# A change to a kernel

A Trainium2 kernel in raw Bass. Each change is traced through the code before it is run; then its result is given, and at the end why.

## The inputs

From the reference program:

~~~python
kernel_name = 'mk_seq_preln_d2_jaxref_r4_0e266a'
~~~

The reference program's inputs, by name, type and shape:

~~~text
L0_attn_x: float32 [1, 4096, 256]
L0_attn_Wk: float32 [64, 256]
L0_attn_Wv: float32 [64, 256]
L0_attn_Wq: float32 [64, 256]
L0_attn_fast_alpha: float32 []
L0_attn_slow_alpha: float32 []
L0_attn_nm_w1: float32 [128, 64]
L0_attn_nm_b1: float32 [128]
L0_attn_nm_w2: float32 [64, 128]
L0_attn_nm_b2: float32 [64]
L0_attn_ir_w1: float32 [64, 256]
L0_attn_ir_b1: float32 [64]
L0_attn_ir_w2: float32 [1, 64]
L0_attn_ir_b2: float32 [1]
L0_attn_pw: float32 [3, 256]
L0_attn_Wo: float32 [256, 64]
L0_attn_norm_w: float32 [64]
L0_ffn_w_router: float32 [256, 8]
L0_ffn_w1: float32 [8, 256, 1024]
L0_ffn_b1: float32 [8, 1024]
L0_ffn_w2: float32 [8, 1024, 256]
L0_ffn_b2: float32 [8, 256]
L1_attn_time_decay: float32 [256]
L1_attn_time_first: float32 [256]
L1_attn_W_tm: float32 [256, 768]
L1_attn_g1: float32 [256]
L1_attn_b1: float32 [256]
L1_attn_tmk: float32 [1, 1, 256]
L1_attn_tmv: float32 [1, 1, 256]
L1_attn_tmr: float32 [1, 1, 256]
L1_attn_W_cm: float32 [256, 1024]
L1_attn_W_cp: float32 [1024, 256]
L1_attn_g2: float32 [256]
L1_attn_b2: float32 [256]
L1_attn_cmk: float32 [1, 1, 256]
L1_attn_cmr: float32 [1, 1, 256]
L1_ffn_w1_w: float32 [1024, 256]
L1_ffn_w1_s: float32 [1024]
L1_ffn_w2_w: float32 [1024, 256]
L1_ffn_w2_s: float32 [1024]
L1_ffn_h1_w: float32 [1024, 1024]
L1_ffn_h1_s: float32 [1024]
L1_ffn_h2_w: float32 [1024, 1024]
L1_ffn_h2_s: float32 [1024]
L1_ffn_w3_w: float32 [256, 1024]
L1_ffn_w3_s: float32 [256]
~~~

## The kernel

This version passes the check below. Parts that the changes do not touch are left out, as marked.

~~~python
import math
import concourse.bass as bass
from concourse import mybir
from contextlib import ExitStack
S, D, DS, HID, NE = 4096, 256, 64, 1024, 8
CH = 128
NC = S // CH
KT = D // 128
BT = 512
NB = S // BT
CPB = BT // CH
PJ = 3 * DS + 3
LOGIT = 0.8472978603872034
SQUARES = 5
LEVELS = SQUARES + 3
# ... lines 16 to 51 left out
def build(nc, A):
# ... lines 53 to 56 left out
    with ctx:
# ... lines 58 to 90 left out
        ident = sb("ident", [128, 128])
# ... lines 92 to 113 left out
        LG = sb("LG", [128, NC, NE], to=pz)
# ... lines 115 to 134 left out
        maskL = sb("maskL", [128, 2, 2, 128], to=pa)
# ... lines 136 to 140 left out
        blam = sb("blam", [128, 2], to=pa)
        alC = sb("alC", [128, 2], to=pa)
        state = sb("state", [128, 2, DS], to=pa)
        st2f = st2[:, :, :].rearrange("p k d -> p (k d)")
        KQT = st1[:, :, :].rearrange("p k n -> p (k n)").rearrange("p (a b c n) -> p a b c n", a=2, b=2, c=4)
        KQ = st2f[:, 0:1024].rearrange("p (a b c n) -> p a b c n", a=2, b=2, c=4)
        Z = sb("partial_sums", [128, 2, 2, 2, DS], to=pa)
        X = st2f[:, 1024:2048].rearrange("p (a b c d n) -> p a b c d n", a=2, b=2, c=2, d=2)
        KR = sb("KR", [128, 2, 2, 2, DS], to=pa)
# ... lines 150 to 155 stand in the diff
        big = sb("big", [128, NC, DS], to=pa)
        ot, ts, vsq = (big[:, n * CPB:(n + 1) * CPB, :] for n in range(3))
        oT2 = big[:, 3 * CPB:4 * CPB, :].rearrange("p (q c) d -> p q (c d)", q=2)
        aN, bN = (big[0:DS, n * CPB:(n + 2) * CPB, :].rearrange("p c d -> p (c d)") for n in (4, 6))
        nsT = sb("nsT", [128, 2, BT], to=pa)
        lg2 = sb("lg2", [128, CPB, NE], to=pa)
        pick = sb("pick", [128, CPB, NE], to=pa)
        mask = sb("mask", [128, CPB, NE], to=pa)
        rkoh = sb("rkoh", [128, CPB, 2, NE], to=pa)
# ... lines 165 to 170 left out
        over = Z[:, 0, 0, :, :].rearrange("p m (e t) -> p (m e) t", t=16)
# ... lines 172 to 175 left out
        B = [bank(f"bank{i}") for i in range(8)]
# ... lines 177 to 192 left out
        g_ps, l_rdy = sem1("gram_in_psum"), sem1("L_ready")
        sq_ps, sq_cp = sem1("square_in_psum"), sem1("square_taken")
        ap_ps, ap_rdy = sem1("LX_in_psum"), sem1("X_ready")
# ... lines 196 to 220 left out
        x_rdy, lq_rdy, mk_cp = sem1("right_side_ready"), sem1("decayed_q_ready"), sem1("decay_rows_ready")
        mk_rdy, mk_ps, mk_out = sem1("masks_ready"), sem1("mask_transposes_in_psum"), sem1("masks_taken")
        half = [slice(m * DS, (m + 1) * DS) for m in range(2)]
# ... lines 224 to 269 left out
        TURNS = NC // 2
# ... lines 271 to 285 left out
        def _(pool):
            go = Steps(pool, p_st)
            go(nc.gpsimd.memset(ident[:, :], 0.0))
            nc.gpsimd.memset(one_m[:, :], 1.0)
            go(nc.gpsimd.memset(tri[:, :], 1.0))
            go(nc.gpsimd.affine_select(out=ident[:, :], in_=ident[:, :], compare_op=ALU.not_equal, fill=1.0,
# ... lines 292 to 348 left out
        def _(dve):
# ... lines 350 to 367 left out
            def z_rows(b):
                for c in range(b * CPB, (b + 1) * CPB):
                    last = V.tensor_scalar(Z1[:, c, 0:D], x_tok[:, c, :], mv[:, c, 0:1], small[:, RSTD, c:c + 1],
                                           ALU.subtract, ALU.mult)
# ... lines 372 to 375 left out
            for m in range(2):
# ... lines 377 to 379 left out
                go(V.tensor_tensor_scan(pw_s[:, m, 1:129], al.broadcast_to([128, 128]), ident[:, :], 0.0,
# ... lines 381 to 383 left out
                V.tensor_scalar(maskL[:, m, 1, :], pw_s[:, m, 0:128], beta[:, m:m + 1], None,
# ... lines 385 to 393 left out
            for m in range(2):
                V.tensor_copy(maskL[:, m, 0, :], B[4][:, m * 128:(m + 1) * 128])
                V.tensor_copy(lamr[half[m], :], B[6][half[m], 128 * (m + 1):128 * (m + 2)]).then_inc(mk_cp, 1)
# ... lines 397 to 414 left out
            def key_sums(b):
                dve.wait_ge(kq2_rdy, b + 1)
                V.tensor_reduce(small[:, RK, blk(b)], big[:, 0:CPB, :], AX.X, ALU.add)
                V.tensor_reduce(small[:, RQ, blk(b)], big[:, CPB:2 * CPB, :], AX.X, ALU.add).then_inc(kq2_out, 1)
                dve.wait_ge(pj_out, 2 * b + 2)
                go(V.tensor_tensor(big[:, 2 * CPB:3 * CPB, :], PR[:, blk(b), pj(0)], PR[:, blk(b), pj(2 * DS)], ALU.mult))
                go(V.tensor_reduce(small[:, QKD, blk(b)], big[:, 2 * CPB:3 * CPB, :], AX.X, ALU.add))
# ... lines 422 to 429 left out
            def share_differences():
                go(V.tensor_tensor(small[:, T2, :], PR[:, :, PJ - 3], PR[:, :, PJ - 2], ALU.max))
                go(V.tensor_tensor(small[:, T2, :], small[:, T2, :], PR[:, :, PJ - 1], ALU.max))
                for n in range(3):
                    last = V.tensor_tensor(small[:, P0 + n, :], PR[:, :, PJ - 3 + n], small[:, T2, :], ALU.subtract)
# ... lines 435 to 450 left out
            for i in range(NB):
# ... lines 452 to 470 left out
                    go(V.memset(state[:, :, :], 0.0))
                if i < 2:
                    for b in (4 + 2 * i, 5 + 2 * i):
                        ln_stats(blk(b))
                if i == 1:
                    variances_of(groups[3])
                if 1 <= i < NB - 1:
                    key_sums(i - 1)
                if i == EARLY // CPB:
# ... lines 480 to 504 stand in the diff
                V.tensor_tensor(Wb[:, j, :].rearrange("p (m n) -> p m n", m=2), X[:, p, j, 0, :, :],
                                B[6][:, 256:384].rearrange("p (m n) -> p m n", m=2), ALU.subtract).then_inc(w_rdy, 1)
            def next_state(t, j):
                c = t * 2 + j
                dve.wait_ge(pp_ps, c + 1)
                for m in range(2):
                    last = V.scalar_tensor_tensor(state[half[m], m, :], state[half[m], m, :], alC[half[m], m:m + 1],
                                                  B[6][half[m], 384 + m * DS:384 + (m + 1) * DS], ALU.mult, ALU.add)
                last.then_inc(f_rdy, 1)
            def partial_outputs(t, j):
                c = t * 2 + j
                k_, v_ = PR[:, c, pj(0)], PR[:, c, pj(DS)]
                by = lambda s_: small[:, s_, c:c + 1]
# ... lines 518 to 524 left out
            def rest_of_outputs(t, j):
                c = t * 2 + j
                k_ = PR[:, c, pj(0)]
                by = lambda s_: small[:, s_, c:c + 1]
# ... lines 529 to 542 left out
            def neuron_gates(b):
                dve.wait_ge(vq_rdy, b + 1)
                go(V.tensor_reduce(small[:, UN, blk(b)], vsq, AX.X, ALU.add))
# ... lines 546 to 550 left out
            def neurons(b):
                q = b % 2
                first = 0.0 if b == 0 else nsT[0:DS, 1 - q, BT - 1:BT]
                V.tensor_tensor_scan(nsT[0:DS, q, :], aN, bN, first, ALU.mult, ALU.add).then_inc(ns_rdy, 1)
# ... lines 555 to 565 left out
            def mean_squares(b):
                dve.wait_ge(os_rdy, b + 1)
                go(V.tensor_reduce(small[:, RO, blk(b)], ts, AX.X, ALU.add))
# ... lines 569 to 595 left out
            bc = lambda a: a.rearrange("p (c o) -> p c o", o=1).broadcast_to([128, CPB, NE])
# ... lines 597 to 601 left out
            def choose(b, n):
                src, m_ = ((LG[:, blk(b), :], M1), (lg2[:, :, :], M2))[n]
                which = (Z1[:, blk(b), WHO], small[:, UN, blk(b)])[n]
                go(V.tensor_reduce(small[:, m_, blk(b)], src, AX.X, ALU.max))
                if n == 1:
                    V.tensor_tensor(ge[:, GS], small[:, M2, blk(b)], small[:, M1, blk(b)], ALU.subtract).then_inc(ge_rdy, 1)
                go(V.tensor_tensor(pick[:, :, :], src, bc(small[:, m_, blk(b)]), ALU.is_equal))
                go(V.scalar_tensor_tensor(pick[:, :, :], pick[:, :, :], -64.0, iota8[:, :, :], ALU.mult, ALU.add))
                go(V.tensor_reduce(which, pick[:, :, :], AX.X, ALU.min))
                go(V.tensor_tensor(OH[:, blk(b), n, :], pick[:, :, :], bc(which), ALU.is_equal))
                if n == 0:
                    V.tensor_tensor(three(ge[:, GA]), src, bc(small[:, M1, blk(b)]), ALU.subtract)
# ... lines 614 to 622 left out
            def gates(b):
                dve.wait_ge(ge_d, b + 1)
                go(V.tensor_reduce(ge[:, GD], three(ge[:, GA]), AX.X, ALU.add))
                go(V.reciprocal(ge[:, GF], ge[:, GD]))
                go(V.tensor_tensor(Z1[:, blk(b), GL], ge[:, GF], ge[:, GS], ALU.mult))
                go(V.tensor_tensor(Z1[:, blk(b), DG], ge[:, GF], Z1[:, blk(b), GL], ALU.subtract))
            def take_ranks(b):
                dve.wait_ge(rk_ps, b + 1)
                rank = B[bank_of(b, "ranks")][:, 64:64 + CPB * NE].rearrange("p (c o e) -> p c o e", o=1, e=NE).broadcast_to([128, CPB, 2, NE])
                V.tensor_tensor(rkoh[:, :, :, :], OH[:, blk(b), :, :], rank, ALU.mult).then_inc(rk_tk, 1)
            def places(b):
                dve.wait_ge(rk_tk, b + 1)
                go(V.tensor_reduce(SF[:, blk(b), :], rkoh[:, :, :, :], AX.X, ALU.add))
# ... lines 636 to 640 left out
            def turn(u):
                t, p, deltas, head, tail = u, u % 2, u < TURNS, u + 1 < TURNS, 1 <= u <= TURNS
                if deltas:
# ... lines 644 to 652 left out
                if deltas:
# ... lines 654 to 658 left out
                if tail:
# ... lines 660 to 664 left out
                if deltas:
# ... lines 666 to 668 left out
                if tail:
                    next_state(t - 1, 0)
                    partial_outputs(t - 1, 0)
                if deltas:
# ... lines 673 to 675 left out
                if tail:
# ... lines 677 to 680 left out
                if deltas:
                    apply(t, p, 4)
                if tail:
# ... lines 684 to 686 left out
                if deltas:
                    apply(t, p, 5)
                if tail:
# ... lines 690 to 693 left out
                if deltas:
# ... lines 695 to 699 left out
                if deltas:
                    apply(t, p, 7)
                if tail and head:
                    partial_outputs(t - 1, 1)
                    rest_of_outputs(t - 1, 1)
                if deltas:
                    dve.wait_ge(ap_rdy, (t + 1) * (2 * LEVELS))
# ... lines 707 to 758 left out
            wide = cnt8[:, 0, :].rearrange("p (e o) -> p e o", o=1).broadcast_to([128, NE, S // TT])
            go(V.tensor_tensor(over[:, :, :], wide,
                               thr[:, :].rearrange("p (o t) -> p o t", o=1).broadcast_to([128, NE, S // TT]), ALU.is_gt))
            go(V.tensor_reduce(cnt8[:, 3, :], over[:, :, :], AX.X, ALU.add))
# ... lines 763 to 768 left out
        def _(act):
            A_ = nc.scalar
            act.dma_start(scal[:, :], A["scalars"].rearrange("(o n) -> o n", o=1).broadcast_to([128, 3])).then_inc(ld_s, 16)
# ... lines 772 to 803 left out
            def prepare(t, p, j):
                c = t * 2 + j
                if t >= 2:
                    act.wait_ge(kqt_ps, c - 3)
                    act.wait_ge(x_rdy, c - 3)
                act.wait_ge(nk_rdy, 1 if c < EARLY else 2)
                by = lambda s_: small[:, s_, c:c + 1]
                A_.activation(KQ[:, p, j, 0, :], PR[:, c, pj(0)], ACT.Copy, scale=by(RK))
                A_.activation(KQ[:, p, j, 2:4, :], PR[:, c, pj(2 * DS)].rearrange("p (o d) -> p o d", o=1).broadcast_to([128, 2, DS]),
                              ACT.Copy, scale=by(RQ))
                A_.activation(KQ[:, p, j, 1, :], PR[:, c, pj(0)], ACT.Copy, scale=by(RKU)).then_inc(kq_rdy, 1)
            def right_side(t, p, j):
# ... lines 816 to 819 left out
                for m in range(2):
                    A_.activation(KR[:, p, j, m, :], KQ[:, p, j, m, :], ACT.Copy, scale=rev[:, m:m + 1])
                    A_.activation(X[:, p, j, 1, m, :], KQ[:, p, j, m, :], ACT.Copy, scale=blam[:, m:m + 1])
                A_.activation(X[:, p, j, 0, 0, :], PR[:, c, pj(DS)], ACT.Copy, scale=beta[:, 0:1])
                A_.activation(X[:, p, j, 0, 1, :], PR[:, c, pj(DS)], ACT.Copy, scale=small[:, UB, c:c + 1]).then_inc(x_rdy, 1)
            def transposed(t, p, j, bk=4):
                c = t * 2 + j
                act.wait_ge(kqt_ps, c + 1)
                if t >= 2:
                    act.wait_ge(lq_rdy, c - 3)
                kqt = B[bk][:, 0:384].rearrange("p (a n) -> p a n", a=3)
                A_.activation(KQT[:, p, j, 0:3:2, :], kqt[:, 0:3:2, :], ACT.Copy)
                A_.activation(GR[half[0], j, 0:3:2, :], kqt[half[0], 0:3:2, :], ACT.Copy)
# ... lines 833 to 844 stand in the diff
                              ACT.Copy).then_inc(yt_rdy, 1)
            def v_squares(b):
                act.wait_ge(pp_rdy, b * CPB + (CPB + 1))
                A_.activation(vsq, PR[:, blk(b), pj(DS)], ACT.Square).then_inc(vq_rdy, 1)
            def decays(b):
                act.wait_ge(gc_ps, b + 1)
                if b >= 1:
                    act.wait_ge(ns_rdy, b)
                A_.activation(aN, B[bank_of(b, "gate")][0:DS, :], ACT.Copy, bias=1.0, scale=-0.1).then_inc(gc_rdy, 1)
# ... lines 854 to 886 left out
            def turn(u):
                t, p, deltas, head, tail = u, u % 2, u < TURNS, u + 1 < TURNS, 1 <= u <= TURNS
                if deltas:
# ... lines 890 to 892 left out
                if tail:
# ... lines 894 to 896 left out
                if deltas:
# ... lines 898 to 904 left out
                if deltas:
# ... lines 906 to 909 left out
                if deltas:
                    square(t, p, 3)
                at(u, 1, 5, rows, 1)
                at(u, 0, 6, gate_exponentials)
                if u == 0:
                    act.wait_ge(sq_rdy, 7)
                    A_.activation(small[:, P0:P0 + 3, :], small[:, P0:P0 + 3, :], ACT.Exp).then_inc(sq_done, 1)
                if deltas:
                    square(t, p, 4)
# ... lines 919 to 924 stand in the diff
                at(u, 1, 3, o_squares)
                at(u, 1, 5, columns, 1)
                at(u, 0, 2, v_squares)
                if t + 2 < TURNS:
                    for j in range(2):
                        prepare(t + 2, p, j)
            roots(1, slice(0, CPB))
            roots(2, slice(CPB, 2 * CPB))
            z_columns(0)
# ... lines 934 to 984 left out
        def _(pe):
            T = nc.tensor
            I_ = ident[:, :]
            pe.wait_ge(mk_rdy, 2)
            for m in range(2):
                T.transpose(B[4][:, m * 128:(m + 1) * 128], maskL[:, m, 1, :], I_)
# ... lines 991 to 1018 left out
            def project(b, h):
# ... lines 1020 to 1027 left out
                elif h == 0:
                    pe.wait_ge(ld_c, 16)
                elif b >= 1:
# ... lines 1031 to 1045 left out
            def transposes(t, p, j, bk=4):
                c = t * 2 + j
                pe.wait_ge(kq_rdy, c + 1)
                if c >= 2:
                    pe.wait_ge(l_rdy, c)
                kq_ = KQ[:, p, j, :, :].rearrange("p a d -> p (a d)")
                for a in (0, 2):
                    last = T.transpose(B[bk][:, a * 128:(a + 1) * 128], kq_[:, a * DS:a * DS + 128], I_)
                last.then_inc(kqt_ps, 1)
            def grams(t, p, j, bk=4):
# ... lines 1056 to 1084 stand in the diff
                pe.wait_ge(pp_rdy, t * 2 + 1)
                for j in range(2):
                    last = T.transpose(B[6][:, j * 128:(j + 1) * 128], X[:, p, j, 1, :, :].rearrange("p m d -> p (m d)"), I_)
                last.then_inc(yt_ps, 1)
            both = state[:, :, :].rearrange("p m d -> p (m d)")
            def y_state(t, j):
                c = t * 2 + j
                pe.wait_ge(yt_rdy, t + 1)
                pe.wait_ge(f_rdy, c + 1)
                pe.wait_ge(pp_rdy, c + 1)
                T.matmul(B[6][:, 256:384], YT[:, j, :], both, start=True, stop=True).then_inc(w_ps, 1)
            def predict(t, p, j):
# ... lines 1097 to 1101 left out
                for m in range(2):
                    T.matmul(B[6][:, m * DS:(m + 1) * DS], QM[:, p, j, m, :], w[:, half[m]], start=False, stop=m == 1)
                T.matmul(B[6][:, 384:512], KR[:, p, j, :, :].rearrange("p m d -> p (m d)"), w,
                         start=True, stop=True).then_inc(pp_ps, 1)
            def gate_columns(b):
# ... lines 1107 to 1109 left out
                for j in range(CPB):
                    c = b * CPB + j
                    last = T.transpose(B[bank_of(b, "gate")][:, j * CH:(j + 1) * CH], small[:, NG_, c:c + 1].broadcast_to([128, 128]), I_)
# ... lines 1113 to 1134 left out
            def output(b):
# ... lines 1136 to 1138 left out
                for i in range(2):
                    for n in range(2):
                        last = T.matmul(B[bank_of(b, "out")[i]][:, n * D:(n + 1) * D], oT2[half[i], n, :], woN[half[i], :],
# ... lines 1142 to 1150 left out
            def z1_columns(b, k):
# ... lines 1152 to 1154 left out
                elif k == 1 and b < LAST:
                    pe.wait_ge(z1T_rdy, 2 * b + 1)
                elif 1 <= b < LAST:
                    pe.wait_ge(rk_tk, b)
                for j in range(CPB):
                    last = T.transpose(B[bank_of(b, "z")[k]][:, j * CH:(j + 1) * CH], Z1[:, b * CPB + j, k * 128:(k + 1) * 128], I_)
                last.then_inc(z1_ps, 1)
            def at(u, parity, lag, stage, *args):
                b = block_of(u, parity, lag)
                if b is not None:
                    stage(b, *args)
            def turn(u):
# ... lines 1167 to 1173 stand in the diff
                        elif n == 1:
                            y_state(t - 1, 0)
                        elif n == 2:
                            predict(t - 1, 1 - p, 0)
                        elif n == 4:
                            y_state(t - 1, 1)
                        elif n == 5:
                            predict(t - 1, 1 - p, 1)
                    if head:
# ... lines 1183 to 1194 left out
                    elif n == 2:
                        at(u, 0, 4, output)
                    elif n == 4:
                        at(u, 1, 5, z1_columns, 0)
                        at(u, 1, 3, neuron_back)
                    elif n == 6:
# ... lines 1201 to 1295 left out
        def mm3(out, a, b, first, last):
            nc.tensor.matmul(out, a[0], b[0], start=first, stop=False)
# ... lines 1298 to 1311 left out
        def _(sp):
# ... lines 1313 to 1325 left out
            for e in range(NE):
# ... lines 1327 to 1329 left out
                if e == 0:
                    for n in range(NE):
                        sp.dma_start(b2s[:, n, :], A["b2"][n:n + 1, :].broadcast_to([128, D])).then_inc(b2_ld, 16)
# ... lines 1333 to 1337 left out
                if e == 2:
                    sp.dma_start(wst, A["W_tm"].rearrange("(k p) n -> p k n", p=128)).then_inc(wt_ld, 16)
                    sp.dma_start(tmr_, A["tm"].rearrange("(o n) -> o n", o=1).broadcast_to([128, 3 * D])).then_inc(wt_ld, 16)
# ... lines 1341 to 1377 left out
        def _(pe):
            T = nc.tensor
            pe.sem_inc(xt_ps, 1)
            def rows_T(n):
                pe.wait_ge(xg_ld, n * 16 + 16)
                for k in range(KT):
                    for j in range(2):
                        last = T.transpose(B[4][:, k * TT + j * 128:k * TT + (j + 1) * 128],
                                           xg[:, j, k * 128:(k + 1) * 128], ident[:, :])
# ... lines 1387 to 1421 left out
        def _(act):
# ... lines 1423 to 1461 left out
            nc.scalar.activation(sc8[:, 0:1], ident[:, 0:1], ACT.Copy)
        @block.vector
        def _(dve):
# ... lines 1465 to 1473 left out
            V.tensor_tensor(w1s[0][1][:, :, :], st1[:, :, :], f32(w1s[0][0][:, :, :]), ALU.subtract).then_inc(ew_rdy, 1)
# ... lines 1475 to 1484 left out
            def rows_split(n):
                dve.wait_ge(xt_ps, n + 2)
                V.tensor_copy(raw_g[:, :, :], xg[:, :, D:ZW]).then_inc(rg_tk, 1)
                src = B[4][:, :].rearrange("p (k n) -> p k n", k=KT)
                V.tensor_copy(xT[0][:, :, :], src).then_inc(x_st, 1)
                dve.wait_ge(x_st, n + 1)
                V.tensor_tensor(xT[1][:, :, :], src, f32(xT[0][:, :, :]), ALU.subtract).then_inc(xT_rdy, 1)
# ... lines 1492 to 1503 left out
            def low_part(w, raw, e, wanted, done):
                dve.wait_ge(wh_rdy, wanted)
                hi, lo = w[e % 2]
                V.tensor_tensor(lo[:, :, :], raw[e % 2][:, :, :], f32(hi[:, :, :]), ALU.subtract).then_inc(done, 1)
            def step(e, t, before, start):
# ... lines 1509 to 1511 left out
                for m in range(0, KH, 2):
# ... lines 1513 to 1524 left out
                    V.tensor_tensor(hs[1][:, m:m + 2, :], h32[:, m:m + 2, :], f32(hs[0][:, m:m + 2, :]),
                                    ALU.subtract).then_inc(h_rdy, 1)
# ... lines 1527 to 1532 left out
            V.tensor_tensor(w2s[0][1][:, :, :], st2[:, :, :], f32(w2s[0][0][:, :, :]), ALU.subtract).then_inc(w2_rdy, 1)
# ... lines 1534 to 1544 left out
        wcm = [pw_.enter_context(nc.sbuf_tensor(f"wcm{h}", [128, KT, HID], f32r, side="right")) for h in "hl"]
        wcp = [pw_.enter_context(nc.sbuf_tensor(f"wcp{h}", [128, KH, D], f32r, side="right")) for h in "hl"]
        XN = pw_.enter_context(nc.sbuf_tensor("XN", [128, KT, BT], fp32, side="right"))
        XN0 = [pw_.enter_context(nc.sbuf_tensor(f"XN0{h}", [128, KT, BT], f32r, side="right")) for h in "hl"]
        kx0 = pw_.enter_context(nc.sbuf_tensor("kx0", [128, KT, BT], fp32, side="right"))
# ... lines 1550 to 1660 left out
        def _(dve):
# ... lines 1662 to 1665 left out
            for q_, s_ in ((QMK, TMK), (QMV, TMV), (QMR, TMR), (QCK, CMK), (QCR, CMR)):
                V.tensor_scalar(vec[:, q_, :], vec[:, s_, :], -1.0, 1.0, ALU.mult, ALU.add)
# ... lines 1668 to 1701 left out
            def exponents(b):
# ... lines 1703 to 1705 left out
                for k in range(KT):
                    last = V.tensor_tensor_scan(stt_[:, MX, k, 1:BT + 1], vec[:, W_, k:k + 1].broadcast_to([128, BT]),
                                                K_[:, k, :], stt_[:, MX, k, 0:1], ALU.add, ALU.max)
                go(last)
                for k in range(KT):
                    last = V.scalar_tensor_tensor(D1[:, k, :], stt_[:, MX, k, 0:BT], vec[:, W_, k:k + 1], K_[:, k, :], ALU.add,
                                                  ALU.subtract)
# ... lines 1713 to 1737 left out
            def result(b):
# ... lines 1739 to 1742 left out
                go(V.tensor_tensor(YA, prev(AV), V_, ALU.subtract))
# ... lines 1744 to 1752 left out
            def channel_weights(n):
# ... lines 1754 to 1758 left out
                V.tensor_tensor(lo, cst[n], f32(hi), ALU.subtract).then_inc(cw_rdy, 1)
            one = lambda a: a.rearrange("p (o n) -> p o n", o=1).broadcast_to([128, KT, BT])
            def first_centred():
                dve.wait_ge(mean_ps, 1)
                V.tensor_tensor(IN[:, 0, 0, :, :], IN[:, 0, 0, :, :], one(B[2][:, :]), ALU.subtract).then_inc(xc_rdy, 1)
            def second_centred():
                dve.wait_ge(mean_ps, 2)
                V.tensor_tensor(IN[:, 1, 0, :, :], IN[:, 1, 0, :, :], one(B[0][:, :]), ALU.subtract).then_inc(xc_rdy, 1)
# ... lines 1767 to 1769 left out
            def first_low_part():
                dve.wait_ge(xn_hi, 1)
                V.tensor_tensor(XN0[1][:, :, :], XN[:, :, :], f32(XN0[0][:, :, :]), ALU.subtract).then_inc(xn_rdy, 1)
            dve.wait_ge(wth_rdy, 1)
            for k in range(KT):
                last = V.scalar_tensor_tensor(wtm[1][:, k, :], wst[:, k, :], vec[:, G1, k:k + 1], f32(wtm[0][:, k, :]),
                                              ALU.mult, ALU.subtract)
# ... lines 1777 to 1807 left out
        def _(act):
            A_ = nc.scalar
            def diagonals():
                act.wait_ge(q_rdy, 1)
                for i, q_ in enumerate((QMK, QMV, QMR)):
                    for k in range(KT):
                        last = A_.activation(dg[:, i * KT + k, :], ident[:, :], ACT.Copy, scale=vec[:, q_, k:k + 1])
                last.then_inc(dg_rdy, 1)
            def root_logs(b):
                act.wait_ge(sq_rdy, SQ + b + 1)
                cs = slice(b * CPB, (b + 1) * CPB)
                A_.activation(small[:, VE1:VE2 + 1, cs], small[:, VE1:VE2 + 1, cs], ACT.Ln).then_inc(lr_d, 1)
# ... lines 1820 to 1893 left out
            def logs(b):
                act.wait_ge(sm_rdy, b + 1)
                A_.activation(stt_[:, LS, :, 1:BT + 1], stt_[:, SM, :, 1:BT + 1], ACT.Ln, bias=epsv[:, 0:1]).then_inc(ln_d, 1)
# ... lines 1897 to 1907 left out
            def first_log():
                act.wait_ge(var_ps, 1)
                A_.activation(rs, B[3][:, :], ACT.Ln, bias=epsv[:, 1:2]).then_inc(lnv, 1)
# ... lines 1911 to 1933 left out
            A_.activation(nI[:, :], ident[:, :], ACT.Copy, scale=-1.0)
# ... lines 1935 to 2000 left out
        def _(pe):
            T = nc.tensor
            def transposed(b, a, o):
                for j in range(CPB):
                    pe.wait_ge(tk_rdy, b * CPB + j + 1)
                    for k in range(KT):
                        last = T.matmul(B[o + k][:, j * CH:(j + 1) * CH], tk[:, j, a, k * 128:(k + 1) * 128], ident[:, :],
# ... lines 2008 to 2019 left out
            def plain(b):
                pe.wait_ge(km_out, 3 * b + 3)
                for j in range(CPB):
                    for k in range(KT):
                        last = T.transpose(B[k][:, j * CH:(j + 1) * CH], x_tok[:, chunk(b, j), k * 128:(k + 1) * 128],
                                           ident[:, :])
# ... lines 2026 to 2140 left out
        def mm(exact, out, w, x, first, last, **more):
            if exact:
                nc.tensor.matmul(out, w, x[0], start=first, stop=False, **more)
                return nc.tensor.matmul(out, w, x[1], start=False, stop=last, **more)
            nc.tensor.matmul(out, f32(w), f32(x[0]), start=first, stop=False, **more)
# ... lines 2146 to 2155 left out
        def _(sp):
# ... lines 2157 to 2195 left out
            for b in range(NB):
                if b + 3 < NB:
                    load(b + 3)
                elif b + 3 == NB:
# ... lines 2200 to 2202 left out
                elif b + 2 == NB:
# ... lines 2204 to 2237 left out
        def _(dve):
            V = nc.vector
            go = steps.on(dve)
            one = lambda a: a.rearrange("p (o n) -> p o n", o=1).broadcast_to([128, KT, BT])
            flat = lambda a: a.rearrange("p k n -> p (k n)")
            def centre(b):
                dve.wait_ge(mean_ps, b + 1)
                V.tensor_tensor(IN[:, b % 2, 0, :, :], IN[:, b % 2, 0, :, :], one(B[0][:, :]), ALU.subtract).then_inc(xc_rdy, 1)
# ... lines 2246 to 2248 left out
            def low_x(b):
                dve.wait_ge(xn_hi, b + 1)
                V.tensor_tensor(XNs[1][b % 2][:, :, :], XN[:, :, :], f32(XNs[0][b % 2][:, :, :]), ALU.subtract).then_inc(xn_rdy, 1)
# ... lines 2252 to 2270 left out
            def low(b, i):
                dve.wait_ge(kk_hi, b * PAIRS + i + 1)
                V.tensor_tensor(kh[1][:, 2 * i:2 * i + 2, :], kq[:, i % 2, :, :], f32(kh[0][:, 2 * i:2 * i + 2, :]),
                                ALU.subtract).then_inc(kk_rdy, 1)
# ... lines 2275 to 2315 left out
            V.tensor_tensor(fT[1][:, :, :], IN[:, 0, 0, :, :], f32(fT[0][:, :, :]), ALU.subtract).then_inc(f_rdy2, 1)
            go(V.tensor_scalar(lowb[:, :], lowb[:, :], 0xFFFF, None, ALU.bitwise_and))
            go(V.tensor_reduce(flw[:, 0:1], lowb[:, :], AX.X, ALU.max))
            go(V.tensor_copy(flg[:, 0:1], flw[:, 0:1]))
            dve.wait_ge(lows_rdy, 2 * NB)
            go(V.tensor_reduce(flg[:, 1:2], lows[:, :, 0], AX.X, ALU.add))
# ... lines 2322 to 2328 left out
        def _(act):
# ... lines 2330 to 2343 left out
            def deviation(b):
# ... lines 2345 to 2347 left out
                A_.activation(rs[:, :], B[1][:, :], ACT.Ln, bias=epsv[:, 1:2]).then_inc(lnv, 1)
# ... lines 2349 to 2368 left out
            def low_halves(j, n):
# ... lines 2370 to 2373 left out
                half = words.bitcast(mybir.dt.uint16).rearrange("p (n t) -> p n t", t=2)[:, :, 0]
                A_.activation(low_out[:, :], half, ACT.Copy, accum_out=lows[:, 2 * j + n, :]).then_inc(lows_rdy, 1)
# ... lines 2376 to 2475 left out
        QB = [sb(f"hidden_quarter_{i}", [128, 4, BT], to=pe_) for i in range(6)]
# ... lines 2477 to 2480 left out
        NPAIR = NB // 2
# ... lines 2482 to 2508 left out
        class Layer:
            def __init__(self, n, into, spare):
# ... lines 2511 to 2517 left out
                X = 4 * (n % 2)
                self.X, self.Y = X, 4 - X
# ... lines 2520 to 2604 left out
        def _(dve):
            V = nc.vector
            dve.wait_ge(sc_ld, 16)
            one = lambda a: a.rearrange("p (o n) -> p o n", o=1).broadcast_to([128, KT, BT])
            def centre(b, bk):
                dve.wait_ge(m2_ps, b - 1)
                V.tensor_tensor(x3n[b % 2][:, :, :], x3n[b % 2][:, :, :], one(B[bk][:, :]), ALU.subtract).then_inc(c2_rdy, 1)
# ... lines 2612 to 2614 left out
            def f_low(b):
                dve.wait_ge(fh_rdy, b)
                V.tensor_tensor(fTs[b % 2][1][:, :, :], x3n[b % 2][:, :, :], f32(fTs[b % 2][0][:, :, :]), ALU.subtract).then_inc(f_rdy2, 1)
# ... lines 2618 to 2622 left out
            def low(use, h):
# ... lines 2624 to 2626 left out
                V.tensor_tensor(lo[:, ks, :], QB[source_of(use)][:, ks, :], f32(hi[:, ks, :]), ALU.subtract).then_inc(ring_rdy, 1)
            def token_sum(lay, what, h):
                ks = slice(2 * h, 2 * h + 2)
                q = lambda i: QB[i][:, ks, :]
                if what == T_3:
# ... lines 2632 to 2635 left out
                    out, a, b_, op = lay.t3, lay.b12, lay.b22, ALU.subtract
                elif what == T_2:
                    dve.wait_ge(t_rdy, summed_tokens(lay.n, T_3, h))
                    out, a, b_, op = lay.t2, lay.t3, lay.b11, ALU.subtract
                elif what == T_1:
                    dve.wait_ge(ring_rdy, 2 * lay.use + h + 1)
                    dve.wait_ge(t_rdy, summed_tokens(lay.n, T_2, h))
                    out, a, b_, op = lay.t1, lay.b11, lay.b12, ALU.subtract
                else:
# ... lines 2645 to 2647 left out
                    out, a, b_, op = lay.t4, lay.t2, lay.b21, ALU.add
                V.tensor_tensor(q(out), q(a), q(b_), op).then_inc(t_rdy, 1)
            def sums(lay, what, m):
                step = (1, 3, 4, 5, 6)[what]
                bank = B[(lay.X if step % 2 == 0 else lay.Y) + m][:, :]
                u2 = U2[:, m, :]
                out, other, op = ((u2, u2, ALU.add), (QB[lay.c12][:, m, :], u2, ALU.add),
                                  (QB[lay.c22][:, m, :], QB[lay.c12][:, m, :], ALU.subtract),
                                  (QB[lay.c12][:, m, :], QB[lay.c12][:, m, :], ALU.add),
                                  (QB[lay.c21][:, m, :], u2, ALU.subtract))[what]
# ... lines 2658 to 2660 left out
                elif what == U_4:
                    dve.wait_ge(ring_rdy, 2 * (lay.use + 4) + 2)
                    dve.wait_ge(mix, mixed(lay.n, U_2, m))
                elif what == C_22:
# ... lines 2665 to 2677 left out
            def layer(lay, nxt):
                first, norm = lay.n % 2 == 0, lay.p + 1 < NPAIR
# ... lines 2680 to 2687 left out
                if first and norm:
# ... lines 2689 to 2692 left out
                if not first and norm:
# ... lines 2694 to 2698 left out
                if not first and norm:
# ... lines 2700 to 2704 left out
                if not first and norm:
                    f_low(b2)
                for m in range(4):
                    sums(lay, C_12, m)
                    if m < 2 and (first or norm):
                        low(lay.use + 7, m)
                if not first and norm:
                    f_low(b3)
                for m in range(4):
                    if first and m < 2:
                        token_sum(nxt, T_3, m)
                    sums(lay, C_21, m)
                    if first and m >= 2:
                        token_sum(nxt, T_2, m - 2)
                    if not first and not norm and m < 2:
# ... lines 2720 to 2754 left out
        def _(act):
# ... lines 2756 to 2765 left out
            def deviation(b, bk):
                act.wait_ge(v2_ps, b - 1)
                A_.activation(rs2[:, b % 2, :], B[bk][:, :], ACT.Ln, bias=epsv[:, 1:2]).then_inc(l2_rdy, 1)
            def inverse(b):
                act.wait_ge(l2_rdy, b - 1)
                A_.activation(rs2[:, b % 2, :], rs2[:, b % 2, :], ACT.Exp, scale=-0.5).then_inc(r2_rdy, 1)
# ... lines 2772 to 2782 left out
            def high(use, h):
# ... lines 2784 to 2789 left out
                else:
# ... lines 2791 to 2793 left out
                    elif lay.n % 2:
                        act.wait_ge(g_act, activated(lay.n - 1, {0: G_11, 2: G_21, 5: G_22}[step], m))
                    else:
                        b, first = {0: (2 * p, 0), 2: (2 * p, 4), 5: (2 * p + 1, 4)}[step]
                        act.wait_ge(gt_rdy, gate_columns_done(b, first + m))
                A_.activation(R[use % 3][0][:, ks, :], QB[source_of(use)][:, ks, :], ACT.Copy).then_inc(hi_rdy, 1)
            def first_copy(lay, m):
# ... lines 2801 to 2803 left out
                A_.activation(U2[:, m, :], B[lay.X + m][:, :], ACT.Copy).then_inc(p1_rdy, 1)
            def gelu(lay, what, m):
                to = (lay.c11, lay.c22, lay.c12, lay.c21)[what]
                row = m if what in (G_11, G_12) else 4 + m
                src = QB[to][:, m, :]
                if what == G_11:
                    act.wait_ge(prod, read(lay.use + 2) - 3 + m)
                    act.wait_ge(t_rdy, summed_tokens(lay.n, T_1, 1))
                    src = B[lay.X + m][:, :]
                else:
                    act.wait_ge(mix, mixed(lay.n, {G_22: C_22, G_12: C_12, G_21: C_21}[what], m))
                A_.activation(QB[to][:, m, :], src, ACT.Gelu,
                              scale=scl[:, off[lay.name] + row:off[lay.name] + row + 1]).then_inc(g_act, 1)
            def layer(lay):
                first, norm = lay.n % 2 == 0, lay.p + 1 < NPAIR
# ... lines 2819 to 2827 left out
                if not first and norm:
# ... lines 2829 to 2831 left out
                    inverse(b2)
                    inverse(b3)
# ... lines 2834 to 2840 left out
                if not first and norm:
                    f_high(b2)
                if first and norm:
# ... lines 2844 to 2848 left out
                if not first and norm:
                    f_high(b3)
                if first and norm:
                    square(b3)
                for m in range(4):
                    gelu(lay, G_12, m)
                    if m < 2 and (first or norm):
                        high(lay.use + 7, m)
                if not first and not norm:
# ... lines 2858 to 2892 left out
        def _(pe):
# ... lines 2894 to 2896 left out
            def mean(b, bk):
                pe.wait_ge(hm_rdy2, b - 1)
                T.matmul(B[bk][:, :], avg[:, :], hs2[:, b % 2, :], start=True, stop=True).then_inc(m2_ps, 1)
            def variance(b, bk):
                pe.wait_ge(hv_rdy2, b - 1)
                T.matmul(B[bk][:, :], avg[:, :], hs2[:, b % 2, :], start=True, stop=True).then_inc(v2_ps, 1)
            def blocks(exact):
                def gated(b):
                    pe.wait_ge(f_rdy2, b + 1)
                    before = layers[b // 2 * 2 - 1]
                    for m in range(4 if b == 0 else 0, KH):
# ... lines 2908 to 2912 left out
                        elif b == 0:
                            pe.wait_ge(gt_rdy, gate_columns_done(b, m - 4))
                        elif m >= 3:
# ... lines 2916 to 2919 left out
                def hidden(lay):
                    n, norm = lay.n, lay.p + 1 < NPAIR
                    b2, b3 = 2 * lay.p + 2, 2 * lay.p + 3
                    def free(step, m):
                        if step == 0:
                            if n % 2:
                                pe.wait_ge(mix, mixed(n - 1, C_12, m))
                            elif m < 2:
# ... lines 2928 to 2933 left out
                        elif step == 1:
                            if n % 2:
                                pe.wait_ge(mix, mixed(n - 1, C_21, m))
                            elif m < 2:
                                pe.wait_ge(gt_rdy, gate_columns_done(2 * lay.p + 1, 7))
                            elif n >= 2:
                                pe.wait_ge(o_rdy2, 2 * (lay.p - 1) + 2)
                        elif step == 2:
                            pe.wait_ge(p1_rdy, 4 * n + m + 1)
                        elif step == 3:
# ... lines 2944 to 2946 left out
                        elif step == 4:
                            pe.wait_ge(g_act, activated(n, G_11, m))
                        elif step == 5:
# ... lines 2950 to 2952 left out
                    for step in range(7):
# ... lines 2954 to 2960 left out
                        for m in range(4):
                            free(step, m)
                            bank = B[(lay.X if step % 2 == 0 else lay.Y) + m][:, :]
# ... lines 2964 to 2969 left out
                def back(p, i):
# ... lines 2971 to 2975 left out
                    for j in range(2):
                        use = 18 * p + 14 + 2 * i + j
                        half = back_source(p, 2 * i + j)[1] in (G_21, G_22)
                        for k in range(4):
                            if k % 2 == 0:
                                pe.wait_ge(ring_rdy, 2 * use + k // 2 + 1)
                            for m in range(KT):
                                last = mm(exact, B[back_bank(p, i) + m][:, :], FW["w3"][:, 4 * half + k, m * 128:(m + 1) * 128],
# ... lines 2984 to 3055 left out
~~~

## The check

Each version is built for the chip and then run in the instruction-level simulator with its race detector on. The run must end, and the outputs must be finite and agree with the reference within bounds. A version can fail by a data race, a semaphore race, a deadlock, NaN or inf, wrong values, a read of memory that it has not written, or a refusal by the build. The simulator fills memory that was never written with NaN and refuses most reads of bytes that still belong to an earlier tile. The race detector takes semaphore waits and drains, with what follows from them, as order. Queue order serves between TensorE's matmuls and transposes, except in the row-tile case below; on another engine it does not order a compute instruction's write after an earlier compute instruction's read, whatever the distance. It also counts as data races, when nothing orders them, two engines on one PSUM bank and 32-partition quadrant, reads included; two matmuls from different row tiles of one tiling mode into one bank and quadrant; and two Pool instructions in which different Q7 cores both read or both write the same 16 partitions, the cores being counted from each operand's start partition. A wait on an engine's compute instruction covers its earlier compute instructions. Most reads of SBUF or PSUM bytes last written under another tensor's name are refused, padding included.

## Change 1, to the kernel above

~~~diff
--- before.py
+++ after.py
@@ -150,6 +150,12 @@
         GR = sb("gram_right_sides", [128, 2, 3, 128], to=pa)
         L = sb("L", [128, 2, 2, 2, 4, 128], to=pa)
         QM = sb("QM", [128, 2, 2, 2, 128], to=pa)
+        Lp = L[:, :, :, :, :, :].rearrange("p b j s a n -> p b j s (a n)")
+        pair = lambda p, j, s_: Lp[:, p, j, s_, 0:256].rearrange("p (m f n) -> p m f n", m=2, f=2)
+        inverse = lambda p, j: Lp[:, p, j, 0, 256:384].rearrange("p (m n) -> p m n", m=2)
+        corner = lambda p, j: Lp[:, p, j, 0, 384:512].rearrange("p (m n) -> p m n", m=2)
+        corner_inverse = lambda p, j: Lp[:, p, j, 1, 256:384].rearrange("p (m n) -> p m n", m=2)
+        twin = Z[:, 1, 0, :, :]
         YT = sb("YT", [128, 2, 128], to=pa)
         lamr = sb("lamr", [128, 128], to=pa)
         Wb = sb("Wb", [128, 2, 128], to=pa)
@@ -480,25 +486,36 @@
                     dve.sem_inc(sq_rdy, 1)
             dve.sem_inc(f_rdy, 1)
             dve.sem_inc(pp_rdy, 1)
+            for h in range(2):
+                for m in range(2):
+                    go(V.tensor_copy(twin[half[h], m, :], ident[half[h], half[h]]))
             def masks(t, p, j, bk=4):
                 c = t * 2 + j
                 dve.wait_ge(g_ps, c + 1)
-                for m in range(2):
-                    gm = B[bk][:, m * 128:(m + 1) * 128].rearrange("p (o n) -> p o n", o=1)
-                    V.tensor_tensor(L[:, p, j, 0, 2 * m:2 * m + 2, :], gm.broadcast_to([128, 2, 128]),
-                                    maskL[:, m, :, :], ALU.mult)
+                gram = B[bk][:, 0:256].rearrange("p (m o n) -> p m o n", m=2, o=1)
+                for h in range(2):
+                    V.tensor_tensor(pair(p, j, 0)[half[h]], gram[half[h], :, :, half[h]].broadcast_to([DS, 2, 2, DS]),
+                                    maskL[half[h], :, :, half[h]], ALU.mult)
+                V.tensor_tensor(corner(p, j)[half[1]], gram[half[1], :, 0, half[0]], maskL[half[1], :, 0, half[0]], ALU.mult)
                 qk = B[bk][:, 256:384].rearrange("p (o n) -> p o n", o=1)
                 V.tensor_tensor(QM[:, p, j, :, :], qk.broadcast_to([128, 2, 128]), maskQ[:, :, :],
                                 ALU.mult).then_inc(l_rdy, 1)
             def apply(t, p, n):
                 for j in range(2):
-                    dve.wait_ge(ap_ps, t * (2 * LEVELS) + (2 * n + j + 1))
+                    inv = inverse(p, j)
+                    x_ = X[:, p, j, :, :, :].rearrange("p a m d -> p (a m d)")
                     if n == 0:
-                        dve.wait_ge(x_rdy, t * 2 + (j + 1))
-                    x_ = X[:, p, j, :, :, :].rearrange("p a m d -> p (a m d)")
-                    z_ = Z[:, j, :, :, :].rearrange("p a m d -> p (a m d)")
-                    V.tensor_tensor(z_ if SQUARES <= n < LEVELS - 1 else x_, x_, B[2 + j][:, 0:256],
-                                    ALU.subtract if n == 0 else ALU.add).then_inc(ap_rdy, 1)
+                        dve.wait_ge(l_rdy, t * 2 + (j + 1))
+                        V.tensor_tensor(inv, twin, pair(p, j, 0)[:, :, 1, :], ALU.subtract).then_inc(ap_rdy, 1)
+                        continue
+                    dve.wait_ge(ap_ps, t * (2 * (LEVELS - 1)) + (2 * (n - 1) + j + 1))
+                    if n <= SQUARES:
+                        V.tensor_tensor(inv, inv, B[2 + j][:, 0:128].rearrange("p (m n) -> p m n", m=2),
+                                        ALU.add).then_inc(ap_rdy, 1)
+                    elif n < LEVELS - 1:
+                        V.tensor_copy(x_, B[2 + j][:, 0:256]).then_inc(ap_rdy, 1)
+                    else:
+                        V.tensor_tensor(x_[half[1]], x_[half[1]], B[2 + j][half[1], 0:256], ALU.subtract).then_inc(ap_rdy, 1)
             def rows_w(t, p, j):
                 c = t * 2 + j
                 dve.wait_ge(w_ps, c + 1)
@@ -833,12 +850,18 @@
                 A_.activation(GR[half[1], j, 1, :], kqt[half[1], 0, :], ACT.Copy).then_inc(kqt_rdy, 1)
             def square(t, p, n):
                 for j in range(2):
-                    act.wait_ge(sq_ps, t * (2 * SQUARES) + (2 * n + j + 1))
-                    src = B[j][:, :].rearrange("p (a n) -> p a n", a=4)
+                    act.wait_ge(sq_ps, t * (2 * SQUARES + 2) + (2 * n + j + 1))
+                    src = B[j][:, 0:256].rearrange("p (m f n) -> p m f n", m=2, f=2)
+                    to = pair(p, j, (n + 1) % 2)
                     if n < SQUARES - 1:
-                        A_.activation(L[:, p, j, (n + 1) % 2, :, :], src, ACT.Copy).then_inc(sq_cp, 1)
+                        A_.activation(to, src, ACT.Copy).then_inc(sq_cp, 1)
                     else:
-                        A_.activation(L[:, p, j, (n + 1) % 2, 1::2, :], src[:, 1::2, :], ACT.Copy).then_inc(sq_cp, 1)
+                        A_.activation(to[:, :, 0, :], src[:, :, 0, :], ACT.Copy).then_inc(sq_cp, 1)
+            def corner_products(t, p):
+                for j in range(2):
+                    act.wait_ge(sq_ps, t * (2 * SQUARES + 2) + (2 * SQUARES + j + 1))
+                    A_.activation(corner_inverse(p, j)[half[0]], B[j][half[0], 0:128].rearrange("p (m n) -> p m n", m=2),
+                                  ACT.Copy).then_inc(sq_cp, 1)
             def yt(t):
                 act.wait_ge(yt_ps, t + 1)
                 A_.activation(YT[:, :, :], B[6][:, 0:256].rearrange("p (j n) -> p j n", j=2),
@@ -919,6 +942,8 @@
                 if head:
                     transposed(t + 1, 1 - p, 1)
                 at(u, 1, 5, columns, 0)
+                if deltas:
+                    corner_products(t, p)
                 if head:
                     right_side(t + 1, 1 - p, 0)
                     right_side(t + 1, 1 - p, 1)
@@ -1056,29 +1081,44 @@
                 pe.wait_ge(kqt_rdy, t * 2 + (j + 1))
                 T.matmul(B[bk][:, 0:384], KQT[:, p, j, 0, :], GR[:, j, :, :].rearrange("p a n -> p (a n)"),
                          start=True, stop=True).then_inc(g_ps, 1)
-            def level(t, p, n, first):
+            def level(t, p, n):
                 for j in range(2):
                     if n == 0:
                         pe.wait_ge(l_rdy, t * 2 + (j + 1))
-                        pe.wait_ge(x_rdy, t * 2 + (j + 1))
                     elif n <= SQUARES:
-                        pe.wait_ge(sq_cp, t * (2 * SQUARES) + (2 * (n - 1) + j + 1))
-                    Ln = L[:, p, j, min(n, SQUARES) % 2, :, :]
+                        pe.wait_ge(sq_cp, t * (2 * SQUARES + 2) + (2 * (n - 1) + j + 1))
+                    elif n == LEVELS - 1:
+                        pe.wait_ge(sq_cp, t * (2 * SQUARES + 2) + (2 * SQUARES + j + 1))
+                    ab, inv = pair(p, j, n % 2), inverse(p, j)
+                    out = B[2 + j][:, 0:256].rearrange("p (a m d) -> p a m d", a=2, m=2)
                     if n < SQUARES:
                         for m in range(2):
-                            a, b_ = Ln[:, 2 * m, :], Ln[:, 2 * m + 1, :]
                             if n < SQUARES - 1:
-                                T.matmul(B[j][:, 256 * m:256 * m + 128], b_, a, start=True, stop=True)
-                            last = T.matmul(B[j][:, 256 * m + 128:256 * m + 256], a, b_, start=True, stop=True)
+                                for h in half:
+                                    T.matmul(B[j][h, 128 * m + 64:128 * m + 128], ab[h, m, 0, :], ab[h, m, 1, :], start=True, stop=True)
+                            for h in half:
+                                last = T.matmul(B[j][h, 128 * m:128 * m + 64], ab[h, m, 1, :], ab[h, m, 0, :], start=True, stop=True)
                         last.then_inc(sq_ps, 1)
-                    if n > 0:
-                        pe.wait_ge(ap_rdy, t * (2 * LEVELS) + (2 * (n - 1) + j + 1))
-                    elif not first:
-                        pe.wait_ge(ap_rdy, t * (2 * LEVELS) + (j - 1))
-                    for m in range(2):
-                        right = X[:, p, j, :, m, :] if n <= SQUARES else Z[:, j, :, m, :]
-                        last = T.matmul(B[2 + j][:, 0:256].rearrange("p (a m d) -> p a m d", a=2, m=2)[:, :, m, :],
-                                        Ln[:, 2 * m + 1, :], right, start=True, stop=True)
+                    if n == 0:
+                        continue
+                    pe.wait_ge(ap_rdy, t * (2 * LEVELS) + (2 * (n - 1) + j + 1))
+                    if n <= SQUARES:
+                        for m in range(2):
+                            for h in half:
+                                last = T.matmul(B[2 + j][h, 64 * m:64 * m + 64], ab[h, m, 0, :], inv[h, m, :], start=True, stop=True)
+                    elif n < LEVELS - 1:
+                        for m in range(2):
+                            last = T.matmul(B[j][half[0], 64 * m:64 * m + 64], corner(p, j)[half[1], m, :], inv[half[1], m, :],
+                                            start=True, stop=True)
+                        last.then_inc(sq_ps, 1)
+                        pe.wait_ge(x_rdy, t * 2 + (j + 1))
+                        for m in range(2):
+                            for h in half:
+                                last = T.matmul(out[h, :, m, :], inv[h, m, :], X[h, p, j, :, m, :], start=True, stop=True)
+                    else:
+                        for m in range(2):
+                            last = T.matmul(out[half[1], :, m, :], corner_inverse(p, j)[half[0], m, :], X[half[0], p, j, :, m, :],
+                                            start=True, stop=True)
                     last.then_inc(ap_ps, 1)
             def y_transposes(t, p):
                 pe.wait_ge(ap_rdy, (t + 1) * (2 * LEVELS))
@@ -1167,7 +1207,7 @@
                 t, p, deltas, head, tail = u, u % 2, u < TURNS, u + 1 < TURNS, 1 <= u <= TURNS
                 for n in range(LEVELS):
                     if deltas:
-                        level(t, p, n, not tail)
+                        level(t, p, n)
                     if tail:
                         if n == 0:
                             y_transposes(t - 1, 1 - p)
~~~

### Trace

**Step 1, the hunks in order.**
- Views over `L` (`Lp`, `pair`, `inverse`, `corner`, `corner_inverse`) and `twin`, a view of `Z`.
- DVE: four `go(V.tensor_copy(twin...))`. `masks` writes 64-wide diagonal blocks and a corner. `apply` becomes: n=0 builds `inv`; n=1..5 update `inv`; n=6 copies into `X`; n=7 subtracts on half 1.
- ACT: `square` takes 256 columns of `B[j]` into `pair(p, j, (n+1)%2)`, with `sq_ps` stride 12. `corner_products` is new.
- ACT turn: `corner_products` sits after `transposed(t+1,..,1)` and `columns` 0.
- PE: `level` uses 64-row tiles, drops the n=0 application and its waits, and writes B[0..3].
- PE turn: `level(t, p, n)` loses its fourth argument.

**Step 2, layout.** Slot s=0 of `L` holds the pair at 0:256, the inverse at 256:384 and the corner at 384:512. Slot s=1 holds the pair at 0:256 and the corner inverse at 256:384. Nothing overlaps, and the tensor name stays `L`. `twin` is `Z[:,1,0]`, and the printed `over` is `Z[:,0,0]`, which is disjoint. Lines 165-170 and 172-175 are left out. `twin` is filled from `ident` through `go` before any `apply`.

**Step 3, operand shapes.** `gram[half[h], :, :, half[h]]` is [64,2,1,64], broadcast to [64,2,2,64], with three free dims. `take_ranks` already uses such a form with a broadcast middle dim. One input is PSUM and one is SBUF, all within the same half. The corner is [64,2,64] on partitions 64-127 for both inputs and the output. These are legal.

**Step 4, algebra.** `maskL[:, m, 1]` comes from the scan over `ident`, so it is strictly upper: f=1 is L^T and f=0 is L.
- `inv` starts as I - L^T. Levels 1..5 add (L^(2^n))^T inv, which reaches L^32. That is exact for 64 rows.
- Square 4 writes f=0 of slot 1, and level 5 reads `pair(p,j,1)` f=0.
- Level 6 gives corner.T @ inv22^T = (inv22 L21)^T on half 0, and `X` becomes inv X by blocks.
- Level 7 subtracts inv22 L21 X0 from X1. The formula is right.

**Step 5, counts.**
- `sq_ps` per turn is 5*2 + 2 = 12, and `sq_cp` is 10 + 2 = 12. Level 7 waits for t*12+10+j+1, which `corner_products` gives.
- `ap_ps` is 7*2 = 14. `apply(7)`, j=1 waits t*14+14.
- `ap_rdy` is 8*2 = 16, which matches the unchanged `(t + 1) * (2 * LEVELS)`.

All agree.

**Step 6, row tiles in one bank and quadrant.** Squares read half h and write half h, so the two row tiles use different quadrants.
- The corner matmul (row half 1) writes `B[j]` half 0 after square 4 from row half 0. Level 5 has already waited on `sq_cp` t*12+9+j, so the two are ordered.
- Level 7 (row half 0) writes `B[2+j]` half 1 after level 6 (row half 1). Between them stands `ap_rdy` t*16+12+j+1.
- In the next turn, square 0 into `B[j]` follows level 7's wait on the corner copy. Level 1 into `B[2+j]` waits for `apply(0)`, which queues behind DVE's wait on level 7.

The Trainium skill's PSUM page warns of exactly this collision, and these waits keep the writes apart.

**Step 7, x_rdy.** The wait left level 0 and `apply(0)`. The first reader of `X` is now level 6, with `pe.wait_ge(x_rdy, t * 2 + (j + 1))` ahead of it. DVE overwrites `X` only after `ap_ps` of that level. Ordered.

**Step 8, corner_products and deadlock.** Level 7 needs ACT to pass `transposed(t+1,..,1)` and `columns` first. `z1_columns` 0 runs at n=4. The place of the head transposes is in left-out lines 1183-1194, so it cannot be fixed. ACT reads them before the copy that level 7 needs, and no printed line puts them after level 7.

**Step 9, who now reads `pair(p,j,0)`.** Before the change only PE read `L`, and ACT's overwrite was ordered by `sq_ps`. Now DVE reads it too, in `apply(0)`: `V.tensor_tensor(inv, twin, pair(p, j, 0)[:, :, 1, :], ALU.subtract)`. ACT overwrites slot 0 in `square` n=1, since `to = pair(p, j, (1+1)%2)`, both f=0 and f=1. Is that overwrite ordered after DVE's read?

Take t=0, j=0:
- DVE: `masks` raises `l_rdy` to 1 or more. `apply(0)` waits `l_rdy` >= 1, reads slot 0, and increments `ap_rdy` to 1.
- PE level 0: waits `l_rdy` >= 1, squares, `sq_ps` = 1 (j=0) and 2 (j=1), then `continue`, with no `ap_rdy` wait.
- ACT square 0: waits `sq_ps` >= 1, writes slot 1, `sq_cp` = 1.
- PE level 1, j=0: waits `sq_cp` >= 1, issues its squares, `sq_ps` = 3. Only afterwards comes `pe.wait_ge(ap_rdy, ... 2*0 + 0 + 1)`.
- ACT square 1, j=0: waits `sq_ps` >= 3 and writes slot 0.

The chain to ACT's write holds only `l_rdy`, `sq_ps` and `sq_cp`. `l_rdy` comes from `masks`, before `apply(0)`. So `ap_rdy` = 1 is not in it.

**Step 10, other links.** For j=1, PE waits `ap_rdy` >= 1 first, but that is `apply(0)` of j=0; the j=1 read would need 2. In a middle turn, t=5, `y_transposes(4)` sits between levels 0 and 1. It waits `ap_rdy` >= 80, the end of turn 4, while `apply(0)` of turn 5 gives 81 and 82. Its `pp_rdy` wait also concerns earlier state. The printed `transposes` wait `l_rdy` >= c, which for the first head chunk is this turn's masks. In the last turn, t=15, the chain is the same. ACT's left-out lines 890-909 could hold a stage with a DVE wait in some turns, but turn 0 has no tail.

**Step 11, later squares.** Square 3 writes slot 0 again, but level 2 has already passed an `ap_rdy` wait for n=1, so the read is covered there. The reads of slot contents by PE's application at n-1 precede the squares of n on the same queue, and `sq_ps` covers them. Only square 1 against `apply(0)` is open.

**Step 12, weighing.** Algebra, counts, quadrants and `X` hold on paper. The open place is a write-after-read between ACT and DVE on `L[:, p, j, 0]`, columns 0:256 (the f=1 parts), with no semaphore path on the printed lines. DVE may well read in time, so values could be right, but the race detector judges by order. The forecast is a data race, met in turn 0.

Verdict before the run: it fails with a data race (chance of passing: 14 in 100).

### Result

The version failed with a data race.

~~~text
RaceCondition: Single-core race (core 0)
WRITE(L) without proper synchronization with prior op READ(L) which is DVE instruction #205, but this WRITE is only synchronized with DVE instructions through #204.
Prior Instruction I-871 : DVE TensorTensor wait:S[L_ready]>=1 out=[dt.float32@L_set+256:[[4096, 128], [1, 128]]] in=[dt.float32@partial_sums_set+256:[[512, 128], [1, 128]], dt.float32@L_set+64:[[4096, 128], [128, 2], [1, 64]]] op=AluOpType.subtract  update:S[X_ready]++1
Current Instruction I-3165 : ACT Activation wait:S[square_in_psum]>=3 out=[dt.float32@L_set:[[4096, 128], [1, 256]]] in=[dt.float32@bank0_set:[[512, 128], [1, 256]], 0, 1, 0] func=ActivationFunctionType.Copy  update:S[square_taken]++1
~~~

## Trying a fix

Step 9 found it: DVE #205 is `apply(0)` for j=0, and the write is ACT `square` n=1, held only by square_in_psum>=3. ACT must also wait for X_ready t*16+j+1; waiting there leaves PE's squares free.

~~~diff
--- before.py
+++ after.py
@@ -852,4 +852,6 @@
                 for j in range(2):
                     act.wait_ge(sq_ps, t * (2 * SQUARES + 2) + (2 * n + j + 1))
+                    if n == 1:
+                        act.wait_ge(ap_rdy, t * (2 * LEVELS) + (j + 1))
                     src = B[j][:, 0:256].rearrange("p (m f n) -> p m f n", m=2, f=2)
                     to = pair(p, j, (n + 1) % 2)
~~~

The new wait counts `apply(0)` of the same turn and j, so its read precedes the overwrite; `square` n=3 follows on the same queue. No count moves, since only DVE raises `ap_rdy` there. A new deadlock would need `apply(0)` behind ACT work later than `square` 1, which is unlikely but rests on left-out lines. The larger risk is a second fault, such as the place of `corner_products` against the head transposes. Chance of passing: 77 in 100.

The patched version passed the check.

The pass confirms that `square` n=1 lacked this one wait, and that neither a deadlock nor a second fault followed in the simulator; the patched version was not run on a chip. The patch cures the fault: ACT's overwrite of slot 0 now follows DVE's read. PE's `pe.wait_ge(ap_rdy, ...)`, moved ahead of the squares in `level` n=1, is another place to mend; that was not run. The forecast's deadlock remark was a guess at left-out lines.

## Why change 1 failed

The deciding rule is that engines are ordered only through semaphores; it comes from the Trainium skill's architecture overview. Before the change, `apply` read `X` and PSUM but not `L`, and PE was the printed reader of `L`, so `sq_ps` covered each overwrite by `square`.

On a chip the hazard is real: a delayed DVE read would take squared values into the inverse. In practice the read probably finishes before two rounds of PE and ACT work; not run.

The trace in hindsight. The forecast was right, and step 9 decided it. Recounted: `sq_ps` 12, `ap_ps` 14 and `ap_rdy` 16 per turn; in turn 5 `apply(0)` gives 81 and 82.

Step 11 holds: square 3 is covered because PE's wait at level 1 on `ap_rdy` precedes its squares of level 3. Step 8 rested on left-out lines. The patched version differs from the failing one by the added wait alone and passed, which settles that doubt and the one over left-out lines in step 2, as far as the simulator goes. Step 10 set the omitted ACT lines 890-909 aside for turn 0 because it has no tail, but some of them stand under `if deltas`, which turn 0 runs too; the message settles that no wait there covers the read.

To carry over. When a change gives a buffer a reader on a new engine, follow each later overwrite's wait back and check that it passes through that reader's own increment or that of a later compute instruction or drain of the same engine, not merely through the one that released the reader.
